# A change to a kernel

A Trainium2 kernel in raw Bass. Each change is traced through the code before it is run; then its result is given, and at the end why.

## The kernel

This version passes the check below.

~~~python
from contextlib import ExitStack
import concourse.bass as bass
from concourse import mybir
F32 = mybir.dt.float32
F32R = mybir.dt.float32r
I32 = mybir.dt.int32
ALU = mybir.AluOpType
ACT = mybir.ActivationFunctionType
AX = mybir.AxisListType
P = 128
M = 39
D = 16
S = 128
STACK = 3
ROWS = STACK * M
SHIFTS = (M + 1) // 2
PAIR_TILES = -(-SHIFTS // STACK)
WINDOW = M + STACK * PAIR_TILES - 1
LAST_ROWS = (SHIFTS - STACK * (PAIR_TILES - 1)) * M
CD = 4
CW = CD * P
FIELDS_IN_BANK = 4
BANKS = -(-M // FIELDS_IN_BANK)
SHORT = BANKS * FIELDS_IN_BANK - M
SLOTS = CD * BANKS
OWNER = "VSSVSSVSVS"
RING = {"V": 2, "S": 4}
V_BANKS, S_BANKS = OWNER.count("V"), OWNER.count("S")
TILE_ACCS = V_BANKS * FIELDS_IN_BANK - SHORT
ACCS = CD * TILE_ACCS
SUMS = 2 + FIELDS_IN_BANK + FIELDS_IN_BANK
POOL_SUMS = 2
LAST_BANK = POOL_SUMS + FIELDS_IN_BANK
PRODUCT_AT = [4 * t + 2 for t in range(PAIR_TILES)]
PAIR_AT = [4 * t + 6 for t in range(PAIR_TILES)]
SCALARS_AT = 1
X1_COPY_AT = 33
X1_SPLIT_AT = 36
TURN_AT = 18
TURN_COPY_AT = 21
FOLD_AT = 6
def fields_of(slot):
    width = FIELDS_IN_BANK - SHORT if slot == 0 else FIELDS_IN_BANK
    first = FIELDS_IN_BANK * slot - (SHORT if slot > 0 else 0)
    return first, width
def nth(slot):
    k, own = divmod(slot, BANKS)
    return k * OWNER.count(OWNER[own]) + OWNER[:own].count(OWNER[own])
def accs_before(slot):
    k, own = divmod(slot, V_BANKS)
    return k * TILE_ACCS + own * FIELDS_IN_BANK - (SHORT if own else 0)
def after(engine, semaphore, value):
    if isinstance(value, int) and value <= 0:
        return
    engine.wait_ge(semaphore, value)
def build(nc, ids, tables, ctx_t, w1_a, w1_b, b1, w2_t, b2, ident,
          w_top1, b_top1, w_top2, b_top2, w_top3, x0_rows, out):
    B = ids.shape[0]
    TILES = B // P
    CHUNKS_IN_TILE = D // CD
    CHUNKS = TILES * CHUNKS_IN_TILE
    PAIRS = CHUNKS // 2
    N1, N2 = w_top1.shape[1], w_top2.shape[1]
    T1, T2 = N1 // P, N2 // P
    CTX = ctx_t.shape[0]
    with ExitStack() as ctx:
        def sb(name, shape, dt=F32):
            return ctx.enter_context(nc.sbuf_tensor(name, shape, dt))
        def psum(name, shape, dt=F32):
            return ctx.enter_context(nc.psum_tensor(name, shape, dt))
        def sem(name):
            return ctx.enter_context(nc.semaphore(name))
        idx_all = sb("idx_all", [P, TILES, M], I32)
        ident_f = sb("ident_f", [P, P])
        w1_sym = sb("w1_sym", [ROWS, PAIR_TILES, S])
        w1_other = sb("w1_other", [ROWS, PAIR_TILES, S])
        w2_f = sb("w2_f", [S, M * S])
        w2_hi = sb("w2_hi", [S, M * S], F32R)
        w2_lo = sb("w2_lo", [S, M * S], F32R)
        b1_col = sb("b1_col", [S, 1])
        b2_rows = sb("b2_rows", [P, S])
        wt1 = sb("wt1", [P, 2, N1])
        wt1_ctx = sb("wt1_ctx", [CTX, N1])
        wt2 = sb("wt2", [P, T1, N2])
        wt3 = sb("wt3", [P, T2])
        bt1 = sb("bt1", [P, T1])
        bt2 = sb("bt2", [P, T2])
        ctx_sb = sb("ctx_sb", [CTX, B])
        gathered = sb("gathered", [P, M, TILES * D])
        staged = [sb(f"staged{i}", [P, CD, M]) for i in range(2)]
        x0_chunk = [sb(f"x0_chunk{i}", [P, CD, M]) for i in range(2)]
        x0_t = [sb(f"x0_t{i}", [2 * M, CW // 2]) for i in range(2)]
        plain = [sb(f"plain{i}", [ROWS, CW]) for i in range(2)]
        rotated = [sb(f"rotated{i}", [ROWS, PAIR_TILES, CW]) for i in range(2)]
        x1 = sb("x1", [S, CW])
        x1_hi = [sb(f"x1_hi{i}", [S, CW], F32R) for i in range(2)]
        x1_lo = [sb(f"x1_lo{i}", [S, CW], F32R) for i in range(2)]
        prods = [sb(f"prods{i}", [P, S_BANKS - 1, FIELDS_IN_BANK * S]) for i in range(2)]
        pool_sum = sb("pool_sum", [P, 3, FIELDS_IN_BANK * S])
        sums = [sb(f"sums{i}", [P, SUMS, S]) for i in range(2)]
        x2 = sb("x2", [P, 2, S])
        p1_chunk = sb("p1_chunk", [S, CHUNKS * P])
        p2_chunk = sb("p2_chunk", [P, CHUNKS * S])
        p1_t = sb("p1_t", [S, B])
        p2 = sb("p2", [P, TILES, S])
        p2_t = sb("p2_t", [S, B])
        h1 = w2_f[:, 0:T1 * B].rearrange("p (t b) -> p t b", t=T1)
        h2 = w2_f[:, T1 * B:(T1 + T2) * B].rearrange("p (t b) -> p t b", t=T2)
        y_row = sb("y_row", [1, B])
        y_bank = {o: [psum(f"y_bank_{o}{i}", [P, FIELDS_IN_BANK * S]) for i in range(RING[o])] for o in "VS"}
        turn_bank = psum("turn_bank", [P, CW])
        x1_bank = psum("x1_bank", [P, CW])
        h1_bank = [turn_bank, x1_bank, *y_bank["V"]]
        p2_bank, *h2_bank, row_bank = y_bank["S"]
        ids_in = sem("ids_in")
        w1_in = sem("w1_in")
        ident_in = sem("ident_in")
        w2_in = sem("w2_in")
        b2_in = sem("b2_in")
        top_in = sem("top_in")
        rows_in = [sem(f"rows_in{i}") for i in range(TILES)]
        out_sent = sem("out_sent")
        w1_zeroed = sem("w1_zeroed")
        w1_done = sem("w1_done")
        w2_hi_done = sem("w2_hi_done")
        w2_lo_done = sem("w2_lo_done")
        x0_staged = sem("x0_staged")
        x0_done = sem("x0_done")
        turned = sem("turned")
        turn_copied = sem("turn_copied")
        x0_sent = sem("x0_sent")
        first_in = [sem(f"first_in{t}") for t in range(PAIR_TILES + 1)]
        rotated_in = [sem(f"rotated_in{i}") for i in range(2)]
        product_done = sem("product_done")
        pairs_done = sem("pairs_done")
        x1_done = sem("x1_done")
        x1_used = sem("x1_used")
        y_full = {o: sem(f"y_full_{o}") for o in "VS"}
        acc_done = sem("acc_done")
        prods_done = sem("prods_done")
        pool_step = sem("pool_step")
        fold_step = sem("fold_step")
        p1_done = sem("p1_done")
        p2_done = sem("p2_done")
        p2_turned = sem("p2_turned")
        p2_t_done = sem("p2_t_done")
        h1_full = sem("h1_full")
        h1_done = sem("h1_done")
        h2_full = sem("h2_full")
        h2_done = sem("h2_done")
        row_full = sem("row_full")
        y_done = sem("y_done")
        POOL_STEPS = 4
        SENT = 4 * 16
        LAST_POOL = POOL_STEPS
        def chunk_pairs(engine, chunk):
            for half in range(2):
                chunk(half, half)
            with engine.Fori(1, PAIRS - 1) as pair:
                for half in range(2):
                    chunk(pair * 2 + half, half)
            for half in range(2):
                chunk(CHUNKS - 2 + half, half)
        def exists(c):
            return not (isinstance(c, int) and c >= CHUNKS)
        block = ctx.enter_context(nc.Block())
        @block.sync
        def _(sp):
            sp.dma_start(idx_all[:], ids.rearrange("(t p) f -> p t f", p=P)).then_inc(ids_in, 16)
            sp.dma_start(ident_f[:], ident).then_inc(ident_in, 16)
            sp.dma_start(w1_sym[:], w1_a).then_inc(w1_in, 16)
            sp.dma_start(w1_other[:], w1_b).then_inc(w1_in, 16)
            sp.dma_start(b1_col[:], b1.rearrange("(s a) -> s a", a=1)).then_inc(w1_in, 16)
            sp.dma_start(w2_f[:], w2_t).then_inc(w2_in, 16)
            sp.dma_start(b2_rows[:], b2.rearrange("(a s) -> a s", a=1).broadcast_to([P, S])).then_inc(b2_in, 16)
            sp.dma_start(wt1[:], w_top1[0:2 * P, :].rearrange("(t p) n -> p t n", p=P)).then_inc(top_in, 16)
            sp.dma_start(wt1_ctx[:], w_top1[2 * P:2 * P + CTX, :]).then_inc(top_in, 16)
            sp.dma_start(wt2[:], w_top2.rearrange("(t p) n -> p t n", p=P)).then_inc(top_in, 16)
            sp.dma_start(wt3[:], w_top3).then_inc(top_in, 16)
            sp.dma_start(bt1[:], b_top1).then_inc(top_in, 16)
            sp.dma_start(bt2[:], b_top2).then_inc(top_in, 16)
            sp.dma_start(ctx_sb[:], ctx_t).then_inc(top_in, 16)
            def windows(half, first, step, count):
                base = x0_rows[half, first:first + 1, :]
                return bass.AP(tensor=base.tensor, offset=base.offset, ap=[[CW, M], [step * CW, count], [1, CW]])
            def rotate(c, half):
                sp.wait_ge(turn_copied, c + 1)
                for odd in range(2):
                    dims = x0_rows[half].rearrange("f (pair odd b) -> odd f pair b", odd=2, b=P)[odd]
                    own = x0_t[half][odd * M:(odd + 1) * M, :].rearrange("f (pair b) -> f pair b", b=P)
                    sp.dma_start(dims[0:M], own).then_inc(x0_sent, 16)
                    sp.dma_start(dims[M:WINDOW], own[0:WINDOW - M]).then_inc(x0_sent, 16)
                sp.wait_ge(x0_sent, (c + 1) * SENT)
                first = isinstance(c, int) and c == 0
                for shift in range(STACK):
                    rows = slice(shift * M, (shift + 1) * M)
                    sp.dma_start(plain[half][rows, :], x0_rows[half, 0:M, :]
                                 ).then_inc(first_in[PAIR_TILES] if first else rotated_in[half], 16)
                    if not first:
                        sp.dma_start(rotated[half][rows, :, :], windows(half, shift, STACK, PAIR_TILES)
                                     ).then_inc(rotated_in[half], 16)
                if first:
                    for t in range(PAIR_TILES):
                        for shift in range(STACK):
                            rows = slice(shift * M, (shift + 1) * M)
                            at = STACK * t + shift
                            sp.dma_start(rotated[half][rows, t, :], x0_rows[half, at:at + M, :]
                                         ).then_inc(first_in[t], 16)
            for half in range(2):
                rotate(half, half)
            with sp.Fori(1, PAIRS) as pair:
                for half in range(2):
                    rotate(pair * 2 + half, half)
            sp.wait_ge(y_done, 1)
            sp.dma_start(out.rearrange("b a -> a b"), y_row[:]).then_inc(out_sent, 16)
            sp.wait_ge(out_sent, 16)
        TOP_DMAS = 7
        @block.gpsimd
        def _(pool):
            def gather(tile, field):
                nc.gpsimd.indirect_dma_start(
                    out=gathered[:, field, tile * D:(tile + 1) * D], out_offset=None, in_=tables[field],
                    in_offset=bass.IndirectOffsetOnAxis(ap=idx_all[:, tile, field:field + 1], axis=0),
                ).then_inc(rows_in[tile], 16)
            def stage(c):
                pool.wait_ge(rows_in[c // CHUNKS_IN_TILE], 16 * M)
                after(pool, turned, c - 1)
                after(pool, x0_done, c - 1)
                nc.gpsimd.tensor_copy(staged[c % 2][:], gathered[:, :, c * CD:(c + 1) * CD].rearrange("p f d -> p d f")
                                      ).then_inc(x0_staged, 1)
            def sum_products(n, k):
                bank = prods[k % 2]
                total = sums[k % 2][:, POOL_SUMS:LAST_BANK, :].rearrange("p a s -> p (a s)")
                step = n * POOL_STEPS
                pool.wait_ge(prods_done, n * S_BANKS + 2)
                nc.gpsimd.tensor_tensor(pool_sum[:, 0], bank[:, 0], bank[:, 1], ALU.add).then_inc(pool_step, 1)
                pool.wait_ge(prods_done, n * S_BANKS + 4)
                nc.gpsimd.tensor_tensor(pool_sum[:, 1], bank[:, 2], bank[:, 3], ALU.add).then_inc(pool_step, 1)
                pool.wait_ge(pool_step, step + 2)
                nc.gpsimd.tensor_tensor(pool_sum[:, 2], pool_sum[:, 0], pool_sum[:, 1], ALU.add).then_inc(pool_step, 1)
                pool.wait_ge(prods_done, n * S_BANKS + 5)
                pool.wait_ge(pool_step, step + 3)
                after(pool, fold_step, n * 2 - 3)
                nc.gpsimd.tensor_tensor(total, pool_sum[:, 2], bank[:, 4], ALU.add).then_inc(pool_step, 1)
            def issued_by(n):
                if n < 0:
                    return M
                tile, at = divmod(n + D - LEAD, D)
                if tile == 0:
                    return M + EARLY + -(-(M - EARLY) * (at - D + LEAD + 1) // LEAD)
                return min(TILES * M, M * (tile + 1) + -(-M * (at + 1) // D))
            LEAD = 9
            EARLY = 22
            pool.wait_ge(ids_in, 16)
            for field in range(M):
                gather(0, field)
            stage(0)
            stage(1)
            issued = M
            for g in range(issued, issued + EARLY):
                gather(*divmod(g, M))
            issued += EARLY
            for n in range(TILES * D):
                upto = issued_by(n)
                for g in range(issued, upto):
                    gather(*divmod(g, M))
                issued = upto
                sum_products(n, n % CD)
                if n % CD == 0 and n // CD + 2 < CHUNKS:
                    stage(n // CD + 2)
        @block.tensor
        def _(pe):
            def turn(c, half):
                pe.wait_ge(x0_staged, c + 1)
                after(pe, turn_copied, c)
                for k in range(0, CD, 2):
                    last = nc.tensor.transpose(turn_bank[0:2 * M, k // 2 * P:(k // 2 + 1) * P],
                                               staged[half][:, k:k + 2, :].rearrange("p d f -> p (d f)"), ident_f[:])
                last.then_inc(turned, 1)
            def contract_pairs(c, half, t):
                if t == 0:
                    after(pe, x1_done, c * 2)
                pe.wait_ge(product_done, c * PAIR_TILES + (t + 1))
                rows = LAST_ROWS if t == PAIR_TILES - 1 else ROWS
                nc.tensor.matmul(x1_bank[:], w1_sym[0:rows, t, :], rotated[half][0:rows, t, :],
                                 start=(t == 0), stop=(t == PAIR_TILES - 1)).then_inc(pairs_done, 1)
            def chunk(c, half):
                pe.wait_ge(x1_done, c * 2 + 2)
                pe.wait_ge(x1_used, c * 2 + 1)
                for slot in range(SLOTS):
                    if exists(c + 2) and slot == TURN_AT:
                        turn(c + 2, half)
                    if exists(c + 1) and slot in PAIR_AT:
                        contract_pairs(c + 1, 1 - half, PAIR_AT.index(slot))
                    k, own = divmod(slot, BANKS)
                    first, width = fields_of(own)
                    cols = slice(first * S, (first + width) * S)
                    hi = x1_hi[half][:, k * P:(k + 1) * P]
                    lo = x1_lo[half][:, k * P:(k + 1) * P]
                    o = OWNER[own]
                    y = y_bank[o][nth(slot) % RING[o]][:, 0:width * S]
                    if o == "V":
                        after(pe, acc_done, c * ACCS + accs_before(nth(slot) - RING[o] + 1))
                    else:
                        after(pe, prods_done, c * (CD * S_BANKS) + (nth(slot) - RING[o] + 1))
                    nc.tensor.matmul(y, hi, w2_hi[:, cols], start=True, stop=False)
                    nc.tensor.matmul(y, hi, w2_lo[:, cols], start=False, stop=False)
                    nc.tensor.matmul(y, lo, w2_hi[:, cols], start=False, stop=True).then_inc(y_full[o], 1)
            pe.wait_ge(ident_in, 16)
            turn(0, 0)
            turn(1, 1)
            pe.wait_ge(w1_done, 1)
            for t in range(PAIR_TILES):
                contract_pairs(0, 0, t)
            pe.wait_ge(w2_hi_done, 1)
            pe.wait_ge(w2_lo_done, 1)
            chunk_pairs(pe, chunk)
            pe.wait_ge(top_in, 16 * TOP_DMAS)
            pe.wait_ge(p1_done, 1)
            for t in range(T1):
                cols = slice(t * P, (t + 1) * P)
                nc.tensor.matmul(h1_bank[t][:], wt1[:, 0, cols], p1_t[:], start=True, stop=False)
                nc.tensor.matmul(h1_bank[t][:], wt1_ctx[:, cols], ctx_sb[:], start=False, stop=False)
            pe.wait_ge(p2_done, 1)
            for b in range(TILES):
                last = nc.tensor.transpose(p2_bank[:, b * P:(b + 1) * P], p2[:, b, :], ident_f[:])
            last.then_inc(p2_turned, 1)
            pe.wait_ge(p2_t_done, 1)
            for t in range(T1):
                nc.tensor.matmul(h1_bank[t][:], wt1[:, 1, t * P:(t + 1) * P], p2_t[:],
                                 start=False, stop=True).then_inc(h1_full, 1)
            for t in range(T1):
                pe.wait_ge(h1_done, t + 1)
                for u in range(T2):
                    last = nc.tensor.matmul(h2_bank[u][:], wt2[:, t, u * P:(u + 1) * P], h1[:, t, :],
                                            start=(t == 0), stop=(t == T1 - 1))
                    if t == T1 - 1:
                        last.then_inc(h2_full, 1)
            for u in range(T2):
                pe.wait_ge(h2_done, u + 1)
                last = nc.tensor.matmul(row_bank[0:1, :], wt3[:, u:u + 1], h2[:, u, :],
                                        start=(u == 0), stop=(u == T2 - 1))
            last.then_inc(row_full, 1)
        @block.scalar
        def _(act):
            def scalars(c, half):
                act.wait_ge(x0_staged, c + 1)
                after(act, acc_done, (c - 1) * ACCS)
                after(act, prods_done, (c - 1) * (CD * S_BANKS))
                nc.scalar.activation(x0_chunk[half][:], staged[half][:], ACT.Copy).then_inc(x0_done, 1)
            def copy_turned(c, half):
                act.wait_ge(turned, c + 1)
                after(act, x0_sent, (c - 1) * SENT)
                nc.scalar.activation(x0_t[half][:], turn_bank[0:2 * M, 0:CW // 2], ACT.Copy).then_inc(turn_copied, 1)
            def finish_x1(c, half):
                act.wait_ge(pairs_done, (c + 1) * PAIR_TILES)
                after(act, x1_used, c * 2)
                nc.scalar.activation(x1[:], x1_bank[:], ACT.Relu, bias=b1_col[:]).then_inc(x1_done, 1)
                nc.scalar.activation(x1_hi[half][:], x1_bank[:], ACT.Relu, bias=b1_col[:]).then_inc(x1_done, 1)
            def chunk(c, half):
                act.wait_ge(x0_done, c + 1)
                for slot in range(SLOTS):
                    if exists(c + 2) and slot == TURN_COPY_AT:
                        copy_turned(c + 2, half)
                    if exists(c + 1):
                        if slot == SCALARS_AT:
                            scalars(c + 1, 1 - half)
                        if slot == X1_COPY_AT:
                            finish_x1(c + 1, 1 - half)
                    k, own = divmod(slot, BANKS)
                    if OWNER[own] != "S":
                        continue
                    first, width = fields_of(own)
                    bank = OWNER[:own].count("S")
                    act.wait_ge(y_full["S"], c * (CD * S_BANKS) + (nth(slot) + 1))
                    if bank == 0:
                        after(act, pool_step, (c * CD + (k - 1)) * POOL_STEPS)
                    if bank < S_BANKS - 1:
                        to = prods[k % 2][:, bank]
                    else:
                        after(act, fold_step, (c * CD + k) * 2 - 3)
                        to = sums[k % 2][:, LAST_BANK:SUMS, :].rearrange("p a s -> p (a s)")
                    for f in range(width):
                        last = nc.scalar.activation(
                            to[:, f * S:(f + 1) * S], y_bank["S"][nth(slot) % RING["S"]][:, f * S:(f + 1) * S],
                            ACT.Copy, scale=x0_chunk[half][:, k, first + f:first + f + 1])
                    last.then_inc(prods_done, 1)
            act.wait_ge(w2_in, 16)
            nc.scalar.activation(w2_hi[:], w2_f[:], ACT.Copy).then_inc(w2_hi_done, 1)
            act.wait_ge(w1_in, 48)
            copy_turned(0, 0)
            copy_turned(1, 1)
            scalars(0, 0)
            finish_x1(0, 0)
            chunk_pairs(act, chunk)
            act.wait_ge(top_in, 16 * TOP_DMAS)
            for t in range(T1):
                act.wait_ge(h1_full, t + 1)
                nc.scalar.activation(h1[:, t, :], h1_bank[t][:], ACT.Relu, bias=bt1[:, t:t + 1]).then_inc(h1_done, 1)
            for u in range(T2):
                act.wait_ge(h2_full, u + 1)
                nc.scalar.activation(h2[:, u, :], h2_bank[u][:], ACT.Relu, bias=bt2[:, u:u + 1]).then_inc(h2_done, 1)
        @block.vector
        def _(dve):
            def multiply_pairs(c, half, t):
                if isinstance(c, int) and c == 0:
                    dve.wait_ge(first_in[PAIR_TILES], 16 * STACK)
                    dve.wait_ge(first_in[t], 16 * STACK)
                else:
                    dve.wait_ge(rotated_in[half], (c + half) * (16 * STACK))
                pairs = rotated[half][:, t, :]
                nc.vector.tensor_tensor(pairs, pairs, plain[half][:], ALU.mult).then_inc(product_done, 1)
            def split_x1(c, half):
                dve.wait_ge(x1_done, c * 2 + 2)
                nc.vector.tensor_tensor(x1_lo[half][:], x1[:], x1_hi[half][:].bitcast(F32),
                                        ALU.subtract).then_inc(x1_used, 1)
                nc.vector.tensor_reduce(p1_chunk[:, bass.ds(c * P, P)], x1[:].rearrange("h (d b) -> h b d", d=CD),
                                        AX.X, ALU.add).then_inc(x1_used, 1)
            def fold(c, k):
                n = c * CD + k
                here = p2_chunk[:, bass.ds(c * S, S)]
                dve.wait_ge(pool_step, n * POOL_STEPS + LAST_POOL)
                dve.wait_ge(prods_done, n * S_BANKS + S_BANKS)
                dve.wait_ge(acc_done, c * ACCS + (k + 1) * TILE_ACCS)
                nc.vector.tensor_reduce(x2[:, k % 2, :], sums[k % 2][:].rearrange("p a s -> p s a"),
                                        AX.X, ALU.add).then_inc(fold_step, 1)
                dve.wait_ge(fold_step, n * 2 + 1)
                if k == 0:
                    nc.vector.tensor_scalar(here, x2[:, k % 2, :], 0.0, None, ALU.max).then_inc(fold_step, 1)
                else:
                    nc.vector.scalar_tensor_tensor(out=here, in0=x2[:, k % 2, :], scalar=0.0, in1=here,
                                                   op0=ALU.max, op1=ALU.add).then_inc(fold_step, 1)
            def chunk(c, half):
                dve.wait_ge(x0_done, c + 1)
                for slot in range(SLOTS):
                    if exists(c + 1):
                        if slot in PRODUCT_AT:
                            multiply_pairs(c + 1, 1 - half, PRODUCT_AT.index(slot))
                        if slot == X1_SPLIT_AT:
                            split_x1(c + 1, 1 - half)
                    k, own = divmod(slot, BANKS)
                    if own == FOLD_AT:
                        if k > 0:
                            fold(c, k - 1)
                        elif not (isinstance(c, int) and c == 0):
                            fold(c - 1, CD - 1)
                    if OWNER[own] != "V":
                        continue
                    first, width = fields_of(own)
                    dve.wait_ge(y_full["V"], c * (CD * V_BANKS) + (nth(slot) + 1))
                    for f in range(width):
                        step = accs_before(nth(slot)) + f
                        y = y_bank["V"][nth(slot) % RING["V"]][:, f * S:(f + 1) * S]
                        x = x0_chunk[half][:, k, first + f:first + f + 1]
                        acc = sums[k % 2][:, (step - k * TILE_ACCS) % 2, :]
                        after(dve, acc_done, c * ACCS + (step - 1))
                        if own == 0 and f == 0:
                            after(dve, fold_step, (c * CD + k) * 2 - 3)
                        if own == 0 and f == 1:
                            nc.vector.tensor_scalar(acc, y, x, None, ALU.mult).then_inc(acc_done, 1)
                        else:
                            start = own == 0 and f == 0
                            nc.vector.scalar_tensor_tensor(out=acc, in0=y, scalar=x, in1=b2_rows[:] if start else acc,
                                                           op0=ALU.mult, op1=ALU.add).then_inc(acc_done, 1)
            dve.wait_ge(w1_in, 48)
            nc.vector.memset(w1_other[0:M, 0, :], 0.0).then_inc(w1_zeroed, 1)
            dve.wait_ge(w1_zeroed, 1)
            nc.vector.tensor_tensor(w1_sym[:], w1_sym[:], w1_other[:], ALU.add).then_inc(w1_done, 1)
            dve.wait_ge(w2_hi_done, 1)
            nc.vector.tensor_tensor(w2_lo[:], w2_f[:], w2_hi[:].bitcast(F32), ALU.subtract).then_inc(w2_lo_done, 1)
            for t in range(PAIR_TILES):
                multiply_pairs(0, 0, t)
            split_x1(0, 0)
            dve.wait_ge(b2_in, 16)
            chunk_pairs(dve, chunk)
            dve.wait_ge(x1_used, CHUNKS * 2)
            nc.vector.tensor_reduce(p1_t[:].rearrange("h (t b) -> h t b", t=TILES),
                                    p1_chunk[:].rearrange("h (t q b) -> h t b q", t=TILES, b=P),
                                    AX.X, ALU.add).then_inc(p1_done, 1)
            fold(CHUNKS - 1, CD - 1)
            dve.wait_ge(fold_step, CHUNKS * CD * 2)
            nc.vector.tensor_reduce(p2[:], p2_chunk[:].rearrange("b (t q s) -> b t s q", t=TILES, s=S),
                                    AX.X, ALU.add).then_inc(p2_done, 1)
            dve.wait_ge(p2_turned, 1)
            nc.vector.tensor_copy(p2_t[:], p2_bank[:]).then_inc(p2_t_done, 1)
            dve.wait_ge(row_full, 1)
            nc.vector.tensor_copy(y_row[:], row_bank[0:1, :]).then_inc(y_done, 1)
def kernel(**inputs):
    import numpy as np
    import concourse.bacc as bacc
    from concourse.bass_utils import run_bass_kernel_spmd
    nc = bacc.Bacc("TRN2", target_bir_lowering=False, num_devices=1)
    arrays = {}
    def dram(name, array):
        array = np.ascontiguousarray(array)
        arrays[name] = array
        return nc.dram_tensor(name, array.shape, mybir.dt.from_np(array.dtype), kind="ExternalInput").ap()
    jj, h = np.divmod(np.arange(ROWS), M)
    shift = STACK * np.arange(PAIR_TILES)[None, :] + jj[:, None]
    here = np.broadcast_to(h[:, None], shift.shape)
    there = (here + shift) % M
    w1 = np.transpose(np.asarray(inputs["L0_rec_W1"]), (1, 2, 0))
    w2 = np.transpose(np.asarray(inputs["L0_rec_W2"]), (1, 2, 0)).reshape(S, M * S)
    def columns(name):
        return np.asarray(inputs[name]).reshape(-1, P).T
    table_names = [f"tbl_{f}" for f in range(M)]
    args = dict(
        ids=dram("ids", inputs["ids"]),
        tables=[dram(n, inputs[n]) for n in table_names],
        ctx_t=dram("ctx_t", np.transpose(np.asarray(inputs["dense_ctx"]))),
        w1_a=dram("w1_a", w1[here, there]), w1_b=dram("w1_b", w1[there, here]),
        b1=dram("b1", inputs["L0_rec_b1"]), w2_t=dram("w2_t", w2), b2=dram("b2", inputs["L0_rec_b2"]),
        ident=dram("ident", np.eye(P, dtype=np.float32)),
        w_top1=dram("w_top1", inputs["W_top1"]), b_top1=dram("b_top1", columns("b_top1")),
        w_top2=dram("w_top2", inputs["W_top2"]), b_top2=dram("b_top2", columns("b_top2")),
        w_top3=dram("w_top3", columns("W_top3")),
    )
    out = nc.dram_tensor("out", (inputs["ids"].shape[0], 1), F32, kind="ExternalOutput").ap()
    x0_rows = nc.dram_tensor("x0_rows", (2, WINDOW, CW), F32).ap()
    build(nc, x0_rows=x0_rows, out=out, **args)
    r = run_bass_kernel_spmd(nc, [arrays], core_ids=[0])
    return r.results[0]["out"]
~~~

## The check

Each version is built for the chip and then run in the instruction-level simulator with its race detector on. The run must end, and the outputs must be finite and agree with the reference within bounds. A version can fail by a data race, a semaphore race, a deadlock, NaN or inf, wrong values, a read of memory that it has not written, or a refusal by the build. The simulator fills memory that was never written with NaN and refuses most reads of bytes that still belong to an earlier tile.

## Change 1, to the kernel above

~~~diff
--- before.py
+++ after.py
@@ -24,20 +24,21 @@
 SHORT = BANKS * FIELDS_IN_BANK - M
 SLOTS = CD * BANKS
 OWNER = "VSSVSSVSVS"
-RING = {"V": 2, "S": 4}
+RING = {"V": 4, "S": 3}
 V_BANKS, S_BANKS = OWNER.count("V"), OWNER.count("S")
 TILE_ACCS = V_BANKS * FIELDS_IN_BANK - SHORT
 ACCS = CD * TILE_ACCS
 SUMS = 2 + FIELDS_IN_BANK + FIELDS_IN_BANK
 POOL_SUMS = 2
 LAST_BANK = POOL_SUMS + FIELDS_IN_BANK
-PRODUCT_AT = [4 * t + 2 for t in range(PAIR_TILES)]
+PRODUCT_AT = [4 * t + 1 for t in range(PAIR_TILES)]
 PAIR_AT = [4 * t + 6 for t in range(PAIR_TILES)]
-SCALARS_AT = 1
-X1_COPY_AT = 33
-X1_SPLIT_AT = 36
-TURN_AT = 18
-TURN_COPY_AT = 21
+SCALARS_AT = 7
+X1_COPY_AT = 32
+X1_SPLIT_AT = 34
+X1_SUM_AT = 38
+TURN_AT = 1
+TURN_COPY_AT = 3
 FOLD_AT = 6
 def fields_of(slot):
     width = FIELDS_IN_BANK - SHORT if slot == 0 else FIELDS_IN_BANK
@@ -108,10 +109,11 @@
         h2 = w2_f[:, T1 * B:(T1 + T2) * B].rearrange("p (t b) -> p t b", t=T2)
         y_row = sb("y_row", [1, B])
         y_bank = {o: [psum(f"y_bank_{o}{i}", [P, FIELDS_IN_BANK * S]) for i in range(RING[o])] for o in "VS"}
-        turn_bank = psum("turn_bank", [P, CW])
         x1_bank = psum("x1_bank", [P, CW])
-        h1_bank = [turn_bank, x1_bank, *y_bank["V"]]
-        p2_bank, *h2_bank, row_bank = y_bank["S"]
+        turn_bank = [x1_bank[0:2 * M, i * (CW // 2):(i + 1) * (CW // 2)] for i in range(2)]
+        h1_bank = y_bank["V"]
+        p2_bank, *h2_bank = y_bank["S"]
+        row_bank = x1_bank
         ids_in = sem("ids_in")
         w1_in = sem("w1_in")
         ident_in = sem("ident_in")
@@ -249,7 +251,7 @@
                 if tile == 0:
                     return M + EARLY + -(-(M - EARLY) * (at - D + LEAD + 1) // LEAD)
                 return min(TILES * M, M * (tile + 1) + -(-M * (at + 1) // D))
-            LEAD = 9
+            LEAD = 7
             EARLY = 22
             pool.wait_ge(ids_in, 16)
             for field in range(M):
@@ -260,26 +262,28 @@
             for g in range(issued, issued + EARLY):
                 gather(*divmod(g, M))
             issued += EARLY
+            stage(2)
             for n in range(TILES * D):
                 upto = issued_by(n)
                 for g in range(issued, upto):
                     gather(*divmod(g, M))
                 issued = upto
                 sum_products(n, n % CD)
-                if n % CD == 0 and n // CD + 2 < CHUNKS:
-                    stage(n // CD + 2)
+                if n % CD == CD - 1 and n // CD + 3 < CHUNKS:
+                    stage(n // CD + 3)
         @block.tensor
         def _(pe):
             def turn(c, half):
                 pe.wait_ge(x0_staged, c + 1)
                 after(pe, turn_copied, c)
+                after(pe, x1_done, c * 2 - 2)
                 for k in range(0, CD, 2):
-                    last = nc.tensor.transpose(turn_bank[0:2 * M, k // 2 * P:(k // 2 + 1) * P],
+                    last = nc.tensor.transpose(turn_bank[half][:, k // 2 * P:(k // 2 + 1) * P],
                                                staged[half][:, k:k + 2, :].rearrange("p d f -> p (d f)"), ident_f[:])
                 last.then_inc(turned, 1)
             def contract_pairs(c, half, t):
-                if t == 0:
-                    after(pe, x1_done, c * 2)
+                if t == 0 and exists(c + 1):
+                    pe.wait_ge(turn_copied, c + 2)
                 pe.wait_ge(product_done, c * PAIR_TILES + (t + 1))
                 rows = LAST_ROWS if t == PAIR_TILES - 1 else ROWS
                 nc.tensor.matmul(x1_bank[:], w1_sym[0:rows, t, :], rotated[half][0:rows, t, :],
@@ -351,7 +355,7 @@
             def copy_turned(c, half):
                 act.wait_ge(turned, c + 1)
                 after(act, x0_sent, (c - 1) * SENT)
-                nc.scalar.activation(x0_t[half][:], turn_bank[0:2 * M, 0:CW // 2], ACT.Copy).then_inc(turn_copied, 1)
+                nc.scalar.activation(x0_t[half][:], turn_bank[half], ACT.Copy).then_inc(turn_copied, 1)
             def finish_x1(c, half):
                 act.wait_ge(pairs_done, (c + 1) * PAIR_TILES)
                 after(act, x1_used, c * 2)
@@ -414,6 +418,7 @@
                 dve.wait_ge(x1_done, c * 2 + 2)
                 nc.vector.tensor_tensor(x1_lo[half][:], x1[:], x1_hi[half][:].bitcast(F32),
                                         ALU.subtract).then_inc(x1_used, 1)
+            def sum_x1(c):
                 nc.vector.tensor_reduce(p1_chunk[:, bass.ds(c * P, P)], x1[:].rearrange("h (d b) -> h b d", d=CD),
                                         AX.X, ALU.add).then_inc(x1_used, 1)
             def fold(c, k):
@@ -438,6 +443,8 @@
                             multiply_pairs(c + 1, 1 - half, PRODUCT_AT.index(slot))
                         if slot == X1_SPLIT_AT:
                             split_x1(c + 1, 1 - half)
+                        if slot == X1_SUM_AT:
+                            sum_x1(c + 1)
                     k, own = divmod(slot, BANKS)
                     if own == FOLD_AT:
                         if k > 0:
@@ -471,6 +478,7 @@
             for t in range(PAIR_TILES):
                 multiply_pairs(0, 0, t)
             split_x1(0, 0)
+            sum_x1(0)
             dve.wait_ge(b2_in, 16)
             chunk_pairs(dve, chunk)
             dve.wait_ge(x1_used, CHUNKS * 2)
~~~

### Trace

1. The hunks, in order.
- Constants: `RING` V 4, S 3; `PRODUCT_AT` 1, 5, …, 25; `SCALARS_AT` 7; `X1_COPY_AT` 32; `X1_SPLIT_AT` 34; new `X1_SUM_AT` 38; `TURN_AT` 1; `TURN_COPY_AT` 3.
- PSUM: `turn_bank` becomes two halves of `x1_bank`; `h1_bank`, `p2_bank`, `h2_bank` and `row_bank` are reassigned.
- Pool: `LEAD` 7; `stage(2)` before the loop; `stage(n // CD + 3)` at `n % CD == 3`.
- PE: `turn` gains a wait on `x1_done`; `contract_pairs` trades its `x1_done` wait for one on `turn_copied`.
- ACT: `copy_turned` reads `turn_bank[half]`.
- DVE: the reduce of `x1` moves into `sum_x1`, at slot 38 and in the prologue.

2. Sizes. The input shapes are not printed. The matmul of `p1_t[:]` into a 512-column bank gives B = 512, so TILES 4, CHUNKS 16, PAIRS 8. SLOTS is 40, ACCS 60, PAIR_TILES 7. PSUM holds 4 + 3 + 1 tensors of 512 fp32, which is 8 banks of 8. `turn_bank[half]` is [78, 256] fp32, written by PE and read by ACT, both legal. `x0_t[half]` is [78, 256] as well.

3. Rings. A chunk has 16 V banks and 24 S banks; 16 % 4 = 0 and 24 % 3 = 0, so `nth(slot) % RING[o]` runs on across chunks. V wait at nth 0: `accs_before(-3)` has divmod (-1, 1), giving -15 + 4 - 1 = -12. The bank's last user was the 3-field bank of k = 3 in the previous chunk, finished at 60c - 15 + 3 = 60c - 12. At nth 4, `accs_before(1)` = 3. S wait at nth 3: `prods_done` ≥ 24c + 1, the copy of nth 0. All three match.

4. Can a transpose meet another access to `x1_bank`? The Trainium skill, "PSUM — Partial Sum Buffer", warns that two engines collide on one bank and quadrant even at disjoint columns, so the halves give no separation by themselves.
- Prologue: `turn(0,0)`, then `copy_turned(0,0)` waits `turned` ≥ 1. `turn(1,1)` waits `turn_copied` ≥ 1. `contract_pairs(0,0,0)` waits `turn_copied` ≥ 2. `finish_x1(0)` waits `pairs_done` ≥ 7 and raises `x1_done` to 2.
- Chunk 0, slot 1: `turn(2,0)` waits `turn_copied` ≥ 2 and `x1_done` ≥ 2·2 - 2 = 2, both reads of `finish_x1(0)`. ACT copies at slot 3 after `turned` ≥ 3. At slot 6 `contract_pairs(1,1,0)` waits `turn_copied` ≥ 3, that copy.
- Chunk 13, the last loop trip: `turn(15)` waits `x1_done` ≥ 28; `contract_pairs(14)` waits `turn_copied` ≥ 16, the final count.
- Chunk 14: `exists(16)` is false, so there is no turn and no wait.
Each access follows the previous one by a semaphore.

5. The removed `after(pe, x1_done, c * 2)`. `contract_pairs(c + 1)` needed 2c + 2, and `chunk` opens with `pe.wait_ge(x1_done, c * 2 + 2)`. That covers chunk 14 too, at 30. The written-bits are safe: the group runs from slot 6 (`start=(t == 0)`) to slot 30, and the transposes at slot 1 lie outside it.

6. Does the earlier turn let `rotate(c + 2)` overwrite live data? It waits `turn_copied` ≥ c + 3 and rewrites `x0_rows[half]`, `plain[half]` and `rotated[half]`, last used for chunk c. The chain is `rotated_in` (or `first_in`) → `multiply_pairs(c)` → `product_done` → `contract_pairs(c)` → `pairs_done` ≥ 7(c + 1) → `finish_x1(c)` → `x1_done` ≥ 2c + 2 → `turn(c + 2)` → `turned` → copy. The new increments of `rotated_in[half]` also come after DVE's waits for chunk c. `x0_t[half]` is guarded by `x0_sent` ≥ 64(c + 1), and SP issues `rotate(c + 1)` only after its own wait for that value.

7. Staging. `stage(2)` waits `turned` ≥ 1 and `x0_done` ≥ 1, both raised in the prologues. At n = 4j + 3, `stage(j + 3)` waits `turned` and `x0_done` ≥ j + 2, that is `turn(j + 1)` in chunk j - 1 and `scalars(j + 1)` at slot 7 of chunk j, the two readers of that buffer. j runs 0 to 12, so stages 3 to 15 are issued, 16 in all.
Are a tile's gathers issued before Pool waits for them?
- `issued_by(0)` = 61 + ceil(17/7) = 64, and `issued_by(6)` = 78.
- `stage(4)` at n = 7: 81 ≥ 78.
- `stage(8)` at n = 23: divmod(32, 16) = (2, 0), 120 ≥ 117.
- `stage(12)` at n = 39: min(156, 159) = 156.
`rows_in[tile]` can reach 624 every time.

8. Is there a cycle?
- PE slot 1 of chunk c needs `x0_staged` ≥ c + 3, raised after `sum_products(4c - 1)`. That needs `prods_done` from slot 37 and `fold_step` from slot 26 of chunk c - 1.
- ACT slot 3 needs PE slot 1; PE slot 6 needs ACT slot 3 and DVE slot 1. DVE slot 1 needs `rotate(c + 1)`, started at slot 3 of chunk c - 1.
- ACT slot 7 needs `x0_staged` ≥ c + 2, `acc_done` ≥ 60c and `prods_done` ≥ 24c, all from earlier chunks. The last two also free `x0_chunk[1 - half]`.
- PE slot 30 needs DVE slot 25; ACT slot 32 needs PE slot 30; DVE slot 34 needs ACT slot 32.
Each of these waits points to an earlier slot.

9. `sum_x1(c + 1)` carries no wait. DVE already passed `dve.wait_ge(x1_done, c * 2 + 2)` in `split_x1`, four slots before. `x1_used` still counts split then sum: PE waits 2c + 1 for `x1_lo`, and `finish_x1(c)` waits 2c, which includes `sum_x1(c - 1)`, before rewriting `x1`. Its neighbour at slot 38 is an accumulation into `sums`, on other bytes. The total is 32, the value awaited before `p1_t`. `x1_hi[1 - half]` and `x1_lo[1 - half]` are rewritten after `pairs_done` from chunk c; the Trainium skill, "PSUM — Partial Sum Buffer", states that matmuls complete in program order.

10. Tail.
- `h1_bank` keeps four banks and `h2_bank` two.
- `p2_bank` and `h2_bank` are written after `p2_done`, behind the last `fold`, which waits for all 384 `prods_done`.
- `row_bank` is `x1_bank`, last read by `finish_x1(15)`; PE waited `x1_done` ≥ 32 at chunk 15.
- The V banks are written after `p1_done`. The last accumulation waits `acc_done` ≥ 958, which covers V0 to V2. The last two reads of V3 precede the `p1_t` reduce in DVE's queue, which the same page calls strict FIFO, and the reduce's completion raises `p1_done`.

11. Weighing. No fault was found. The riskiest new access is the `start=True` matmul of `contract_pairs(c + 1)` into `x1_bank` while ACT could still read `turn_bank[half]`. It is closed by `pe.wait_ge(turn_copied, c + 2)`. The reverse hazard, a transpose over a bank that `finish_x1` still reads, is closed by `after(pe, x1_done, c * 2 - 2)`. The version is expected to pass.

Verdict before the run: it passes the check (chance of passing: 90 in 100).

### Result

The version passed the check.

## Why change 1 passed

A near version failed with a data race:

~~~text
PsumBankConflict: PSUM bank conflict (core 0): Activation READ(x1_bank) and the earlier PE WRITE(x1_bank) both use PSUM bank 7, partitions 0-31, and nothing orders them: the earlier instruction is PE instruction #4 and engine Activation is only synchronized with PE instructions through #2.
Prior Instruction I-1329 :  PE Matmult out=[dt.float32@x1_bank_set+384:[[512, 78], [1, 128]]] in=[dt.float32@ident_f_set:[[128, 128], [1, 128]], dt.float32@staged1_set+78:[[156, 128], [1, 78]]] start_tensor_calc=True stop_tensor_calc=True is_transpose=True tile_size=(128, 128) tile_position=(0, 0)  update:S[turned]++1
[cut]
~~~

From that version to this one:

~~~diff
--- before.py
+++ after.py
@@ -276,4 +276,5 @@
             def turn(c, half):
                 pe.wait_ge(x0_staged, c + 1)
+                after(pe, turn_copied, c)
                 after(pe, x1_done, c * 2 - 2)
                 for k in range(0, CD, 2):
~~~

The change puts both `turn_bank` halves in `x1_bank`, so transposes and ScalarE copies share one bank. The deciding rule is in the Trainium skill, "PSUM — Partial Sum Buffer": two engines collide on one bank and quadrant even at disjoint columns. The message applies the same test, naming bank 7, partitions 0-31.

The tight place is the prologue, where `turn(0, 0)` and `turn(1, 1)` are issued back to back. At c = 1, `after(pe, x1_done, c * 2 - 2)` has value 0 and emits nothing. Only `after(pe, turn_copied, c)` holds the second turn until `copy_turned(0, 0)` has finished.

The near version lacks that line. I-1329 writes `x1_bank_set+384` (256 + 128) from `staged1_set+78` (2 × 39) and raises `turned`, so it is the second transpose of `turn(1, 1)`, PE instruction #4. The reader is synchronized only through #2, which is `turned` ≥ 1, so it is `copy_turned(0, 0)` on columns 0 to 255, the only ScalarE read of `x1_bank` that waits for no later PE instruction. The columns differ and the bank is the same.

For later turns the line repeats a wait already passed: `contract_pairs(c)` waited `turn_copied` ≥ c + 2 before `turn(c + 2)`. Neither version has a chip result (not run).

The trace in hindsight. Step 4 decided it: it applied the bank and quadrant rule to the two halves and recorded that `turn(1,1)` waits `turn_copied` ≥ 1, the wait whose removal gives the conflict. Step 11 named two other waits, for the access it called riskiest and for the reverse hazard, and left this one out, although it is the only guard of the prologue pair. Steps 2 and 10 rested on input shapes that are not printed (B = 512, four `h1_bank` and two `h2_bank` entries in use); the pass agrees with them. The pass also settles, for the simulator only, that the race detector accepts the queue-order arguments of steps 9 and 10.

To carry over. When two PSUM buffers become column halves of one bank, check that every TensorE write into one half is ordered by a semaphore against another engine's read of the other half. Evaluate the waits for the prologue trips, where a value of 0 or less makes `after` emit nothing.
